# A change to a kernel

A Trainium2 kernel in raw Bass. Each change is traced through the code before it is run; then its result is given, and at the end why.

## The inputs

From the reference program:

~~~python
kernel_name = 'mk_prb_d1_jaxref_r2_949864'
_drawn_inputs = setup_inputs
def setup_inputs(seed: int=0):
    np.random.seed(seed)
    _w = jnp.asarray
    def _L0_attn_setup():
        import jax, jax.numpy as jnp
        import numpy as np
        D_MODEL = 512
        NHEAD = 16
        WIN = 128
        key = jax.random.key(seed)
        k0, k1, k2 = jax.random.split(key, 3)
        B, S = (4, 2048)
        x = jax.random.normal(k0, (B, S, D_MODEL), dtype=jnp.float32)
        Wqkv = jax.random.normal(k1, (D_MODEL, 3 * D_MODEL), dtype=jnp.float32) * 0.02
        bqkv = jnp.zeros((3 * D_MODEL,), dtype=jnp.float32)
        Wout = jax.random.normal(k2, (D_MODEL, D_MODEL), dtype=jnp.float32) * 0.02
        bout = jnp.zeros((D_MODEL,), dtype=jnp.float32)
        return {'x': x, 'Wqkv': Wqkv, 'bqkv': bqkv, 'Wout': Wout, 'bout': bout}
    _L0_attn_in = _L0_attn_setup()
    def _L0_ffn_setup():
        import jax, jax.numpy as jnp
        import numpy as np
        def _bitlinear(x, w_latent):
            scale = jax.lax.stop_gradient(jnp.clip(jnp.mean(jnp.abs(w_latent), axis=1, keepdims=True), 1e-05, None))
            tern = jnp.clip(jnp.round(w_latent / scale), -1.0, 1.0)
            w = w_latent + jax.lax.stop_gradient(tern - w_latent)
            return x @ (w * scale).T
        key = jax.random.key(seed)
        ks = jax.random.split(key, 6)
        dim, hidden, rank = (512, 2048, 16)
        B, S = (4, 2048)
        x = jax.random.normal(ks[0], (B, S, dim), dtype=jnp.float32)
        w_fc = 0.02 * jax.random.normal(ks[1], (hidden, dim), dtype=jnp.float32)
        w_proj = 0.02 * jax.random.normal(ks[2], (dim, hidden), dtype=jnp.float32)
        u = 0.02 * jax.random.normal(ks[3], (hidden, rank), dtype=jnp.float32)
        v = 0.02 * jax.random.normal(ks[4], (rank, dim), dtype=jnp.float32)
        fast_b = jax.random.normal(ks[5], (rank, rank), dtype=jnp.float32)
        gate = jnp.float32(0.05)
        return {'x': x, 'fast_b': fast_b, 'w_fc': w_fc, 'w_proj': w_proj, 'u': u, 'v': v, 'gate': gate}
    _L0_ffn_in = _L0_ffn_setup()
    _d = {'L0_attn_x': _L0_attn_in['x'], 'L0_attn_Wqkv': _L0_attn_in['Wqkv'], 'L0_attn_bqkv': _L0_attn_in['bqkv'], 'L0_attn_Wout': _L0_attn_in['Wout'], 'L0_attn_bout': _L0_attn_in['bout'], 'L0_ffn_fast_b': _L0_ffn_in['fast_b'], 'L0_ffn_w_fc': _L0_ffn_in['w_fc'], 'L0_ffn_w_proj': _L0_ffn_in['w_proj'], 'L0_ffn_u': _L0_ffn_in['u'], 'L0_ffn_v': _L0_ffn_in['v'], 'L0_ffn_gate': _L0_ffn_in['gate']}
    _x0 = _d['L0_attn_x']
    _d['L0_attn_x'] = jax.random.normal(jax.random.fold_in(jax.random.key(seed), 1), (1, 8192, 512), dtype=_x0.dtype)
    del _x0
    return _d
def setup_inputs(seed=0):
    import zlib
    import numpy as np
    out = dict(_drawn_inputs(seed))
    spreads = {'L0_attn_bqkv': (0.0, 0.8), 'L0_attn_bout': (0.0, 2.0)}
    factors = {'L0_attn_Wqkv': 30.347,
     'L0_ffn_fast_b': 8.0,
     'L0_ffn_u': 8.0,
     'L0_ffn_v': 8.0,
     'L0_attn_Wout': 6.109}
    for name, (base, spread) in spreads.items():
        noise = np.random.default_rng([zlib.crc32(name.encode()), seed]).standard_normal(out[name].shape)
        drawn = base * np.exp(spread * noise) if base else spread * noise
        out[name] = jnp.asarray(drawn.astype(out[name].dtype))
    for name, factor in factors.items():
        out[name] = (out[name] * factor).astype(out[name].dtype)
    return out
~~~

## The kernel

This version passes the check below. Parts that the changes do not touch are left out, as marked.

~~~python
from contextlib import ExitStack
import concourse.bass as bass
from concourse import mybir
F32 = mybir.dt.float32
F32R = mybir.dt.float32r
BF16 = mybir.dt.bfloat16
F16 = mybir.dt.float16
ALU = mybir.AluOpType
ACT = mybir.ActivationFunctionType
AX_X = mybir.AxisListType.X
P = 128
D = 512
DC = D // P
H = 16
DH = D // H
HC = P // DH
# ... lines 17 to 145 left out
def attention(nc, x, Wqkv, bqkv, Wout, bout, partial):
    NBLK = x.shape[0] // P
    NT = NBLK // 2
    T = 2 * P
    UNIT = 2 * HC
    STEPS = DC * UNIT
    GROUPS = STEPS // HC
    ctx = ExitStack()
    with ctx:
# ... lines 155 to 170 left out
        prepare_attention(nc, x, Wqkv, bqkv, Wout, bout, wqkv_hi, wqkv_lo, wout_hi, wout_lo, qk_bias, out_bias, ident,
                          minus_half, job_ps, [tuple(xT[:, :, half, col:col + P] for xT in (xT_hi, xT_lo))
                                               for half, col in places])
# ... lines 174 to 179 left out
        stack = [sb(f"stack{c}", [3 * DH, HC, 3, T], F32R) for c in range(DC)]
# ... lines 181 to 188 left out
        o_rcp = sb("o_rcp", [P, 2, HC], F32)
# ... lines 190 to 199 left out
        def key_runs(par, b, w0, w1):
            if par:
                return [(w0, w0 // 2, w0 % 2, w1 - w0)]
            return [(w, 1 - w // 2, w % 2, n) for w, n in ((w0, min(w1, 2) - w0), (2, w1 - 2)) if n > 0]
# ... lines 204 to 206 left out
        def pe_project_qk(bank, par, c, part):
            is_k, half = divmod(part, 2)
            col = is_k * D + c * P
            out = job_ps[:, bank, is_k * T:(is_k + 1) * T]
            for n in range(half * 6, half * 6 + 6):
# ... lines 212 to 217 left out
        def pe_project_v(bank, half, b, part):
            for n in range(part * 3, part * 3 + 3):
# ... lines 220 to 222 left out
                last = nc.tensor.matmul(job_ps[:, bank, :], a[:, k, half, b * P:(b + 1) * P], w[:, k, 2 * D:3 * D],
# ... lines 224 to 232 left out
            return ap[:, :, first:first + DH]
        with ExitStack() as pro:
            def psem(name):
                return pro.enter_context(nc.semaphore(name))
            mask_set, ones_set = psem("mask_set"), psem("ones_set")
            job_filled, hi_done, job_freed = psem("pro_job_filled"), psem("pro_hi"), psem("pro_job_freed")
            v2_done, v_done = psem("pro_v2"), psem("pro_v_done")
            block = pro.enter_context(nc.Block())
            @block.gpsimd
            def _(pool):
                nc.gpsimd.memset(mask[:, :], 0.0).then_inc(mask_set, 1)
                nc.gpsimd.memset(values[:, :, :, :, 0:1], 1.0).then_inc(ones_set, 1)
                pool.wait_ge(mask_set, 1)
                nc.gpsimd.affine_select(out=mask[:, 0:P], in_=mask[:, 0:P], compare_op=ALU.is_ge, fill=NEG,
                                        base=0, pattern=[[1, P]], channel_multiplier=-1).then_inc(mask_set, 1)
                nc.gpsimd.affine_select(out=mask[:, 2 * P:3 * P], in_=mask[:, 2 * P:3 * P], compare_op=ALU.is_ge,
                                        fill=NEG, base=0, pattern=[[-1, P]], channel_multiplier=1).then_inc(mask_set, 1)
                pool.wait_ge(job_freed, 1)
                slot = values[:, 0, 1, :, :]
                rest = v_rest[:, 0, :].rearrange("p (h d) -> p h d", h=H)
                nc.gpsimd.tensor_copy(head_columns(slot, 1 + DH), rest).then_inc(v2_done, 1)
                pool.wait_ge(v2_done, 1)
                nc.gpsimd.tensor_tensor(head_columns(slot, 1 + 2 * DH), rest, head_columns(slot, 1 + DH),
                                        ALU.subtract).then_inc(v_done, 1)
            @block.scalar
            def _(act):
                act.wait_ge(job_filled, 1)
                act.wait_ge(ones_set, 1)
                nc.scalar.copy(head_columns(values[:, 0, 1, :, :], 1),
                               job_ps[:, 0, :].rearrange("p (h d) -> p h d", h=H)).then_inc(hi_done, 1)
                act.wait_ge(job_filled, 2)
                for c in range(DC):
                    last = nc.scalar.activation(k0_parts[:, c, 0, :], job_ps[:, 1, c * P:(c + 1) * P], ACT.Identity,
                                                bias=qk_bias[:, DC + c:DC + c + 1], scale=1.0)
                last.then_inc(hi_done, 1)
            @block.vector
            def _(dve):
                dve.wait_ge(hi_done, 1)
                nc.vector.tensor_tensor(v_rest[:, 0, :].rearrange("p (h d) -> p h d", h=H),
                                        job_ps[:, 0, :].rearrange("p (h d) -> p h d", h=H),
                                        head_columns(values[:, 0, 1, :, :], 1), ALU.subtract).then_inc(job_freed, 1)
                dve.wait_ge(hi_done, 2)
                for c in range(DC):
                    nc.vector.scalar_tensor_tensor(k0_parts[:, c, 1, :], job_ps[:, 1, c * P:(c + 1) * P],
                                                   qk_bias[:, DC + c:DC + c + 1], k0_parts[:, c, 0, :].bitcast(F32),
                                                   ALU.add, ALU.subtract)
            @block.tensor
            def _(pe):
                for part in range(4):
                    last = pe_project_v(0, 1, 1, part)
                last.then_inc(job_filled, 1)
                for c in range(DC):
                    for n in range(3 * DC):
                        k, pass_ = divmod(n, 3)
                        w = wqkv_lo if pass_ == 2 else wqkv_hi
                        a = xT_lo if pass_ == 1 else xT_hi
                        last = nc.tensor.matmul(job_ps[:, 1, c * P:(c + 1) * P], w[:, k, D + c * P:D + (c + 1) * P],
                                                a[:, k, 1, P:2 * P], start=(n == 0), stop=(n == 3 * DC - 1))
                last.then_inc(job_filled, 1)
        FULL = [("qk", 2), ("qk", 3), ("out", 0), ("out", 1), ("qk", 0), ("qk", 1), ("v", 0), ("v", 1)]
        HEAD = [("qk", 0), ("qk", 1), ("v", 0), ("v", 1)]
        FIRST = [j for j in FULL if j[0] != "out"]
        LAST = FULL[:4]
        TAIL = [("out", 0), ("out", 1)]
        PARTS = STEPS // len(FULL)
        RIDERS = {5: ("oT", 3, 0), 6: ("oT", 3, 1), 16: ("oT", 0, 0), 17: ("oT", 0, 1), 22: ("oT", 1, 0),
# ... lines 299 to 305 stand in the diff
        JOB_LAG = 2
        def jobs_of(i):
            if isinstance(i, int):
                return FIRST if i == 0 else LAST if i == NT - 1 else FULL
            return FULL
        def job_at(i, s):
            n, part = divmod(s, PARTS)
            return FULL[n] if FULL[n] in jobs_of(i) else None, part
        def rider_at(i, s):
            rider = RIDERS.get(s)
            if rider and isinstance(i, int):
                if (i == 0 and rider[0:2] == ("oT", 3)) or (i == NT - 1 and rider[0] == "x"):
                    return None
            return rider
        def job_number(i, job):
            if isinstance(i, int) and i == 0:
                return len(HEAD) + FIRST.index(job)
            return (i - 1) * len(FULL) + len(HEAD) + len(FIRST) + FULL.index(job)
        def split_number(i, job):
            if isinstance(i, int) and i == 0:
                return len(HEAD) + FIRST.index(job)
            return i * len(FIRST) + len(HEAD) + FIRST.index(job)
        def bank_of(i, job):
            return FULL.index(job) % 2
        def tail_number(job):
            return job_number(NT - 1, LAST[-1]) + 1 + TAIL.index(job)
        def rider_count(i, rider):
            return STEPS * i + RIDER_STEP[rider] + 1 - TURN
        ticks = {e: sem(f"ticks_{n}") for n, e in (("dve", nc.vector.engine), ("pool", nc.gpsimd.engine),
                                                   ("sp", nc.sync.engine))}
        x_here = [sem(f"x_here{r}") for r in range(2)]
        ln_step = [sem(f"ln_step{r}") for r in range(2)]
        xn_done = sem("xn_done")
        job_filled = sem("job_filled")
        hi_done = sem("job_hi_done")
        job_freed = sem("job_freed")
        stacked = [[sem(f"stacked{h}_{r}") for r in range(2)] for h in range(HC)]
        k0_stacked = [[sem(f"k0_stacked{c}_{h}") for h in range(HC)] for c in range(DC)]
        v2_done = sem("v2_done")
        v_done = sem("v_done")
        v_carried = sem("v_carried")
        scores_done = sem("scores_done")
        neg_done = sem("neg_scores_done")
        probs_done = sem("probs_done")
        pT_done = sem("probs_transposed")
        pT_hi_done = sem("pT_hi_done")
        pT_lo_done = sem("pT_lo_done")
        pv_done = sem("pv_done")
        o_summed = sem("o_summed")
        o_done = sem("o_heads_done")
        y_here = [sem(f"y_here{b}") for b in range(2)]
        y_biased = sem("y_biased")
        y_stored = [sem(f"y_stored{b}") for b in range(2)]
        block = ctx.enter_context(nc.Block())
        def window(i, s):
            b = (s % UNIT) // HC
            first = 1 if isinstance(i, int) and i == 0 and b == 0 else b
            last = 3 if isinstance(i, int) and i == NT - 1 and b == 1 else b + 3
            return first, last
        def stack_k0(queue, c, heads):
            for h in heads:
                for row, part in enumerate((0, 0, 1)):
                    queue.dma_start(stack[c][row * DH:(row + 1) * DH, h, 2, P:2 * P].bitcast(F32),
                                    k0_parts[h * DH:(h + 1) * DH, c, part, :].bitcast(F32)
                                    ).then_inc(k0_stacked[c][h], 16)
        def where(s):
            return s // UNIT, (s % UNIT) // HC, s % HC
        def back(i, s, n):
            return (i, s - n) if s >= n else (i - 1, s - n + STEPS)
        def exists(i):
            return not (isinstance(i, int) and i < 0)
        def parity_back(par, s, n):
            return par if s >= n else 1 - par
        def tiles(eng, tile):
            tile(0, 0)
            with eng.Fori(0, (NT - 2) // 2) as pair:
                for u in range(2):
                    tile(2 * pair + 1 + u, (1 + u) % 2)
            tile(NT - 1, (NT - 1) % 2)
        assert NT % 2 == 0 and len(FULL) % 2 == 0 and len(FIRST) % 2 == 0 and len(HEAD) % 2 == 0
        @block.sync
        def _(sp):
            def stack_qk(i, par, c):
                r = c % 2
                settle(sp, ticks)
                wait(sp, scores_done, STEPS * (i - 1) + UNIT * (c + 1))
                settle(sp, ticks)
                for h in range(HC):
# ... lines 394 to 412 left out
            def tile(i, par):
                first = isinstance(i, int) and i == 0
                last = isinstance(i, int) and i == NT - 1
# ... lines 416 to 418 left out
                for c in range(2, DC):
                    if first:
                        stack_k0(sp, c, range(HC))
# ... lines 422 to 438 left out
            for b in range(2):
                load_y(NT - 1, b)
            for b in range(2):
                sp.wait_ge(job_freed, tail_number(("out", b)) + 1)
                sp.dma_start(block_rows(partial, 2 * (NT - 1) + b), y[:, b, :]).then_inc(y_stored[b], 16)
            for b in range(2):
                sp.wait_ge(x_here[b], 16 * NT)
                sp.wait_ge(y_stored[b], 16 * (NT + 1))
        @block.gpsimd
        def _(pool):
            def finish_values(parity, r, number, count):
# ... lines 450 to 454 left out
                pool.wait_ge(v2_done, count + 1)
                nc.gpsimd.tensor_tensor(head_columns(slot, 1 + 2 * DH), rest, head_columns(slot, 1 + DH),
                                        ALU.subtract).then_inc(v_done, 1)
            def normalise(i, g):
                c, b = g // 2, g % 2
                pool.wait_ge(o_summed, GROUPS * i + g + 1)
# ... lines 461 to 464 left out
                nc.gpsimd.tensor_tensor(o_heads[:, c % 2, b, :].rearrange("p (h d) -> p h d", h=HC),
                                        o_sum[:, g % 2, :].rearrange("p (h d) -> p h d", h=HC),
                                        o_rcp[:, g % 2, :].unsqueeze(2).to_broadcast([P, HC, DH]), ALU.mult
# ... lines 468 to 471 left out
            stack_k0(pool, 0, range(2, HC))
            stack_k0(pool, 1, range(HC))
            finish_values(0, 0, HEAD.index(("v", 0)), 0)
            finish_values(0, 1, HEAD.index(("v", 1)), 1)
            def tile(i, par):
                first = isinstance(i, int) and i == 0
                last = isinstance(i, int) and i == NT - 1
                for r in range(2):
                    if not last:
                        inverse_std(pool, nc, stats[:, r, :], minus_half, ln_step[r], 5 * i + 3)
                    if r == 0 and not first:
                        finish_values(par, 1, job_number(i - 1, ("v", 1)), 2 * i + 1)
                        normalise(i - 1, GROUPS - 1)
# ... lines 485 to 492 left out
                normalise(i, 6)
            tiles(pool, tile)
            normalise(NT - 1, GROUPS - 1)
            for b in range(2):
                add_bias(NT - 1, b)
        @block.scalar
        def _(act):
            def qk_hi(i, c, number, bank):
                r = c % 2
                act.wait_ge(job_filled, number + 1)
                for h in range(HC):
                    wait(act, stacked[h][r], 48 * (2 * i + c // 2))
                nc.scalar.activation(qk_parts[:, r, 0, :], job_ps[:, bank, 0:T], ACT.Identity,
                                     bias=qk_bias[:, c:c + 1], scale=1.0)
                nc.scalar.activation(qk_parts[:, r, 2, :], job_ps[:, bank, T:2 * T], ACT.Identity,
                                     bias=qk_bias[:, DC + c:DC + c + 1], scale=1.0).then_inc(hi_done, 1)
            def v1(i, parity, r, number, bank):
                act.wait_ge(job_filled, number + 1)
                wait(act, pv_done, STEPS * (i - 1))
                nc.scalar.copy(head_columns(values[:, parity, 2 + r, :, :], 1),
                               job_ps[:, bank, :].rearrange("p (h d) -> p h d", h=H)).then_inc(hi_done, 1)
            def exp(i, s):
                _, b, _ = where(s)
                w0, w1 = window(i, s)
                n, r = STEPS * i + s, s % 2
                cols = slice((w0 - b) * P, (w1 - b) * P)
                act.wait_ge(neg_done, n + 1)
                wait(act, pT_done, n - 1)
                nc.scalar.activation(probs[:, r, cols], neg_scores[:, r, cols], ACT.Exp,
                                     bias=neg_max[:, s % 4:s % 4 + 1], scale=-1.0).then_inc(probs_done, 1)
            def pT_high(i, s, par=0, rider=None):
                _, b, _ = where(s)
                w0, w1 = window(i, s)
                n, r = STEPS * i + s, s % 2
                cols = slice((w0 - b) * P, (w1 - b) * P)
                act.wait_ge(pT_done, n + 1)
                wait(act, pv_done, n - 3)
                last = nc.scalar.copy(pT_hi[:, s % 4, cols], pT_ps[:, r, cols])
                if rider:
                    last = nc.scalar.copy(rider_cells(par, rider)[0], pT_ps[:, r, RIDER_COLS])
                last.then_inc(pT_hi_done, 1)
            def job(i, par, j):
                kind, a = j
                number, bank = job_number(i, j), bank_of(i, j)
                if kind == "qk":
                    qk_hi(i + 1 if a < 2 else i, a, number, bank)
                elif kind == "v":
                    v1(i + 1, 1 - par, a, number, bank)
            def normalise_x(i, r):
                act.wait_ge(ln_step[r], 5 * i + 5)
                nc.scalar.activation(x_in[:, r, :], x_in[:, r, :], ACT.Identity,
                                     bias=stats[:, r, 3:4], scale=stats[:, r, 2:3]).then_inc(xn_done, 1)
            for c in range(2):
                qk_hi(0, c, c, c)
            for b in range(2):
                v1(0, 0, b, 2 + b, b)
            def tile(i, par):
                for s in range(STEPS):
                    exp(i, s)
                    pi, ps = back(i, s, TURN)
                    if exists(pi):
                        pT_high(pi, ps, par, rider_at(i, s))
                    j, part = job_at(i, s)
                    if j and part == PARTS - 1:
                        job(i, par, j)
# ... lines 558 to 564 stand in the diff
        def _(dve):
            def mask_scale_max(i, s):
                _, b, _ = where(s)
                w0, w1 = window(i, s)
                n, r = STEPS * i + s, s % 2
                cols = slice((w0 - b) * P, (w1 - b) * P)
                dve.wait_ge(scores_done, n + 1)
                wait(dve, probs_done, n - 1)
                settle(dve, ticks)
                nc.vector.tensor_tensor_reduce(out=neg_scores[:, r, cols], in0=score_ps[:, r, cols],
                                               in1=mask[:, cols], scale=-SCORE_SCALE, scalar=3e38, op0=ALU.add,
                                               op1=ALU.min, accum_out=neg_max[:, s % 4:s % 4 + 1]).then_inc(neg_done, 1)
            def pT_low(i, s, par=0, rider=None):
                _, b, _ = where(s)
                w0, w1 = window(i, s)
                n, r = STEPS * i + s, s % 2
                cols = slice((w0 - b) * P, (w1 - b) * P)
                dve.wait_ge(pT_hi_done, n + 1)
                last = nc.vector.tensor_tensor(pT_lo[:, s % 4, cols], pT_ps[:, r, cols], pT_hi[:, s % 4, cols],
                                               ALU.subtract)
                if rider:
                    hi, lo = rider_cells(par, rider)
                    last = nc.vector.tensor_tensor(lo, pT_ps[:, r, RIDER_COLS], hi.bitcast(F32), ALU.subtract)
                last.then_inc(pT_lo_done, 1)
            def fold(i, g):
                n, r = GROUPS * i + g, g % 2
                cols = o_ps[:, r, 0:HC * VW].rearrange("p (h w) -> p h w", h=HC)
                dve.wait_ge(pv_done, HC * (n + 1))
                wait(dve, o_done, n - 1)
                nc.vector.reciprocal(o_rcp[:, r, :].unsqueeze(2), cols[:, :, 0:1])
                nc.vector.tensor_reduce(o_sum[:, r, :].rearrange("p (h d) -> p h d", h=HC),
                                        cols[:, :, 1:VW].rearrange("p h (k d) -> p h d k", k=3),
                                        AX_X, ALU.add).then_inc(o_summed, 1)
            def qk_lo(c, hi_number, bank):
                r = c % 2
                dve.wait_ge(hi_done, hi_number + 1)
                nc.vector.scalar_tensor_tensor(qk_parts[:, r, 1, :], job_ps[:, bank, 0:T], qk_bias[:, c:c + 1],
                                               qk_parts[:, r, 0, :].bitcast(F32), ALU.add, ALU.subtract)
                nc.vector.scalar_tensor_tensor(qk_parts[:, r, 3, :], job_ps[:, bank, T:2 * T],
                                               qk_bias[:, DC + c:DC + c + 1], qk_parts[:, r, 2, :].bitcast(F32),
                                               ALU.add, ALU.subtract).then_inc(job_freed, 1)
            def v_remainder(parity, r, hi_number, bank, count):
                dve.wait_ge(hi_done, hi_number + 1)
                wait(dve, v_done, count - 1)
                nc.vector.tensor_tensor(v_rest[:, r, :].rearrange("p (h d) -> p h d", h=H),
                                        job_ps[:, bank, :].rearrange("p (h d) -> p h d", h=H),
                                        head_columns(values[:, parity, 2 + r, :, :], 1), ALU.subtract
                                        ).then_inc(job_freed, 1)
            def job(i, par, j):
                kind, a = j
                bank = bank_of(i, j)
                if kind == "qk":
                    qk_lo(a, split_number(i, j), bank)
                elif kind == "v":
                    v_remainder(1 - par, a, split_number(i, j), bank, 2 * i + 2 + a)
                else:
                    add_out(i - 1, a, job_number(i, j), bank)
            def add_out(i, b, number, bank):
                dve.wait_ge(job_filled, number + 1)
                dve.wait_ge(y_biased, 2 * i + b + 1)
                nc.vector.tensor_tensor(y[:, b, :], job_ps[:, bank, :], y[:, b, :], ALU.add).then_inc(job_freed, 1)
            def layernorm(i, r, stage):
                if stage == 0:
                    dve.wait_ge(x_here[r], 16 * (i + 1))
                    nc.vector.bn_stats(bn[:, r, :], x_in[:, r, :]).then_inc(ln_step[r], 1)
                    return
                dve.wait_ge(ln_step[r], 5 * i + (stage if stage < 3 else 4))
                if stage == 1:
                    settle(dve, ticks)
                    nc.vector.bn_aggr(stats[:, r, 0:2], bn[:, r, :]).then_inc(ln_step[r], 1)
                elif stage == 2:
                    nc.vector.tensor_scalar(stats[:, r, 1:2], stats[:, r, 1:2], EPS, None, ALU.add
                                            ).then_inc(ln_step[r], 1)
                else:
                    nc.vector.scalar_tensor_tensor(stats[:, r, 3:4], stats[:, r, 0:1], -1.0, stats[:, r, 2:3],
                                                   ALU.mult, ALU.mult).then_inc(ln_step[r], 1)
            for c in range(2):
                qk_lo(c, c, c)
            for b in range(2):
                v_remainder(0, b, 2 + b, b, b)
            def tile(i, par):
                for s in range(STEPS):
                    mask_scale_max(i, s)
                    pi, ps = back(i, s, LOW)
                    if exists(pi):
                        ri, rs = back(i, s, LOW - TURN)
                        pT_low(pi, ps, parity_back(par, s, LOW - TURN), rider_at(ri, rs))
                    gi, gs = back(i, s, FOLD)
                    if exists(gi) and gs % HC == HC - 1:
                        fold(gi, gs // HC)
                    if ("v", 0) in jobs_of(i):
                        for r, stage in LN_STEPS.get(s, ()):
                            layernorm(i, r, stage)
                    if s == CARRY_STEP and ("v", 0) in jobs_of(i):
                        dve.wait_ge(v_done, 2 * i + 2)
                        wait(dve, pv_done, STEPS * i)
                        nc.vector.tensor_copy(values[:, 1 - par, 0:2, :, :], values[:, par, 2:4, :, :]
                                              ).then_inc(v_carried, 1)
                    ji, js = back(i, s, JOB_LAG)
                    j, part = job_at(ji, js) if exists(ji) else (None, 0)
                    if j and part == PARTS - 1:
# ... lines 666 to 673 stand in the diff
                                    ALU.subtract).then_inc(pT_lo_done, 1)
            for b in range(2):
                add_out(end, b, tail_number(("out", b)), b)
        @block.tensor
        def _(pe):
            def scores(i, par, s):
                c, b, h = where(s)
                w0, w1 = window(i, s)
                n = STEPS * i + s
                if b == 0:
                    pe.wait_ge(stacked[h][c % 2], 48 * (2 * i + c // 2 + 1))
                if isinstance(i, int) and i == 0 and b == 0:
# ... lines 686 to 692 stand in the diff
                last.then_inc(scores_done, 1)
            def transpose_probs(i, s, ti=0, rider=None):
                _, b, _ = where(s)
                w0, w1 = window(i, s)
                n, r = STEPS * i + s, s % 2
                wait(pe, pT_lo_done, n - 1)
                if rider:
                    kind, c, rb = rider
                    if kind == "oT":
                        pe.wait_ge(o_done, GROUPS * (ti - 1 if c == DC - 1 else ti) + 2 * c + rb + 1)
                        in_ = o_heads[:, c % 2, rb, :]
                    else:
                        pe.wait_ge(xn_done, 2 * ti + rb + 1)
                        in_ = x_in[:, rb, c * P:(c + 1) * P]
                    nc.tensor.transpose(pT_ps[:, r, RIDER_COLS], in_, ident[:, :])
                pe.wait_ge(probs_done, n + 1)
                for w in range(w0 - b, w1 - b):
                    last = nc.tensor.transpose(pT_ps[:, r, w * P:(w + 1) * P], probs[:, r, w * P:(w + 1) * P],
                                               ident[:, :])
                last.then_inc(pT_done, 1)
            def probs_times_values(i, par, s):
                c, b, h = where(s)
                w0, w1 = window(i, s)
                n, r, g = STEPS * i + s, s % 4, s // HC
                pe.wait_ge(pT_lo_done, n + 1)
                if h == 0:
                    wait(pe, o_summed, GROUPS * i + g - 1)
                if s == 0:
                    wait(pe, v_carried, i)
                    pe.wait_ge(v_done, 2 * i + 1)
                if s == HC:
                    pe.wait_ge(v_done, 2 * i + 2)
                col = h * VW
                for w in range(w0, w1):
                    t = slice((w - b) * P, (w - b + 1) * P)
                    v = values[:, par, w, c * HC + h, :]
                    nc.tensor.matmul(o_ps[:, g % 2, col:col + VW], pT_hi[:, r, t], v,
                                     start=(w == w0), stop=False)
                    last = nc.tensor.matmul(o_ps[:, g % 2, col:col + 1 + 2 * DH], pT_lo[:, r, t], v[:, 0:1 + 2 * DH],
                                            start=False, stop=(w == w1 - 1))
                last.then_inc(pv_done, 1)
            def project_out(bank, b, part):
                for n in range(part * 3, part * 3 + 3):
                    k, pass_ = divmod(n, 3)
                    w = wout_lo if pass_ == 2 else wout_hi
                    a = oT_lo if pass_ == 1 else oT_hi
                    last = nc.tensor.matmul(job_ps[:, bank, :], a[:, k, b * P:(b + 1) * P], w[:, k, :],
                                            start=(n == 0), stop=(n == 3 * DC - 1))
                return last
            def job_part(i, par, j, part):
                kind, a = j
                number, bank = job_number(i, j), bank_of(i, j)
                if part == 0:
                    pe.wait_ge(job_freed, number - 1)
                if kind == "qk":
                    if a == 0 and part < 2:
                        pe.wait_ge(pT_lo_done, rider_count(i, ("x", 2 * part + 1, 1)))
                    last = pe_project_qk(bank, 1 - par if a < 2 else par, a, part)
                elif kind == "v":
                    last = pe_project_v(bank, 1 - par, a, part)
                else:
                    if a == 0 and part == 0:
                        pe.wait_ge(pT_lo_done, rider_count(i - 1, ("oT", 2, 1)))
                    if a == 0 and part == PARTS - 1:
                        pe.wait_ge(pT_lo_done, rider_count(i, ("oT", 3, 1)))
                    last = project_out(bank, a, part)
                if part == PARTS - 1:
                    last.then_inc(job_filled, 1)
            for c in range(2):
                for part in range(PARTS):
                    last = pe_project_qk(c, 0, c, part)
                last.then_inc(job_filled, 1)
            for b in range(2):
                pe.wait_ge(job_freed, b + 1)
                for part in range(PARTS):
                    last = pe_project_v(b, 0, b, part)
# ... lines 769 to 788 stand in the diff
            for b in range(2):
                last = nc.tensor.transpose(pT_ps[:, 0, b * P:(b + 1) * P], o_heads[:, (DC - 1) % 2, b, :], ident[:, :])
            last.then_inc(pT_done, 1)
            for b in range(2):
                pe.wait_ge(job_freed, tail_number(("out", b)) - 1)
                for part in range(PARTS):
                    if b == 0 and part == PARTS - 1:
                        pe.wait_ge(pT_lo_done, STEPS * NT + 1)
                    last = project_out(b, b, part)
                last.then_inc(job_filled, 1)
def prepare_feed_forward(nc, fast_b, w_fc, w_proj, u, v, gate, ident, fc_T, proj_T, fc_scale2, proj_scale,
                         low_in_hi, low_in_lo, low_out):
    F = w_fc.shape[0]
    FB = F // P
    R = v.shape[0]
    COLS = F // D
    UNITS = FB + DC * COLS
    BUFS = 8
    with ExitStack() as ctx:
        def sb(name, shape, dt=F32):
            return ctx.enter_context(nc.sbuf_tensor(name, shape, dt))
        def sem(name):
            return ctx.enter_context(nc.semaphore(name))
        fc_in = sb("fc_in", [P, BUFS, D])
        proj_in = sb("proj_in", [P, DC, F])
        absolute = sb("absolute", [P, F])
        abs_sum = sb("abs_sum", [P, FB + DC])
        scale = sb("scale", [P, FB + DC])
        inv_scale = sb("inv_scale", [P, FB + DC])
        neg_round = sb("neg_round", [P, 1])
        ones = sb("ones", [P, P])
        diagonal = sb("diagonal", [P, DC, P])
        gate_wide = sb("gate_wide", [P, 1])
        v_in = sb("v_in", [R, D])
        fast_T = sb("fast_T", [R, R])
        u_in = sb("u_in", [P, FB, R])
        gated_u = sb("gated_u", [P, FB, R])
        u_wide = sb("u_wide", [P, FB, 3 * DH])
        turn_ps = ctx.enter_context(nc.psum_tensor("turn_ps", [P, 4, D], F32))
        scale_ps = ctx.enter_context(nc.psum_tensor("scale_ps", [P, D], F32))
        low_ps = ctx.enter_context(nc.psum_tensor("low_ps", [P, DC * R], F32))
        fc_here = [sem(f"fc_here{n}") for n in range(BUFS)]
        proj_here = [sem(f"proj_here{n}") for n in range(DC)]
        small_here = sem("small_here")
        zeroed, ident_done, round_set, consts_set = (
            sem("f_ident_zeroed"), sem("f_ident_done"), sem("round_set"), sem("f_consts_set"))
        act_summed, proj_summed = sem("abs_summed_by_act"), sem("abs_summed_by_dve")
        scale_done, inv_done, clipped, quantised = sem("scale_done"), sem("inv_done"), sem("clipped"), sem("quantised")
        turned, copied = sem("turned"), sem("copied")
        diag_done, scale_summed, low_summed, low_hi_done, prep_done = (
            sem("diag_done"), sem("scale_summed"), sem("low_summed"), sem("low_hi_done"), sem("prep_done"))
        gated, u_done, u_turned, u_copied = sem("gated"), sem("u_done"), sem("u_turned"), sem("u_copied")
        block = ctx.enter_context(nc.Block())
        @block.sync
        def _(sp):
            for n in range(FB):
                if n >= BUFS:
                    sp.wait_ge(turned, n - BUFS + 1)
                sp.dma_start(fc_in[:, n % BUFS, :], w_fc[n * P:(n + 1) * P, :]).then_inc(fc_here[n % BUFS], 16)
                if n >= 6 and n % 3 == 0 or n == FB - 1:
                    k = min(n // 3 - 2, DC - 1)
                    sp.dma_start(proj_in[:, k, :], w_proj[k * P:(k + 1) * P, :]).then_inc(proj_here[k], 16)
        @block.gpsimd
        def _(pool):
            nc.gpsimd.memset(neg_round[:, :], -ROUND).then_inc(round_set, 1)
            identity_on_pool(pool, nc, ident, zeroed, ident_done)
# ... lines 855 to 931 left out
        def _(pe):
            pe.wait_ge(ident_done, 1)
            for n in range(UNITS):
                if n < FB:
                    blk, first, src = n, 0, fc_in[:, n % BUFS, :]
                else:
                    blk, first = FB + (n - FB) // COLS, (n - FB) % COLS * D
                    src = proj_in[:, blk - FB, :]
                pe.wait_ge(quantised, blk + 1)
# ... lines 941 to 1005 left out
def feed_forward(nc, x, partial, fast_b, w_fc, w_proj, u, v, gate, out):
# ... lines 1007 to 1009 left out
    T = NB * P
    NT = x.shape[0] // T
    LAG = 2
    assert FB % 2 == 0 and NT % 2 == 0
    with ExitStack() as ctx:
# ... lines 1015 to 1061 left out
        def tiles(eng, tile):
            tile(0, 0)
            with eng.Fori(0, (NT - 2) // 2) as pair:
                for n in range(2):
                    tile(2 * pair + 1 + n, (1 + n) % 2)
            tile(NT - 1, (NT - 1) % 2)
        def is_last(i):
            return isinstance(i, int) and i == NT - 1
        def back(i, s, n):
            return (i, s - n) if s >= n else (i - 1, s - n + FB)
        def exists(i):
            return not (isinstance(i, int) and i < 0)
        @block.sync
        def _(sp):
# ... lines 1076 to 1094 left out
            for b in range(NB):
                sp.wait_ge(y_done, NB * (NT - 1) + b + 1)
                sp.dma_start(block_rows(out, NB * (NT - 1) + b), y[:, b, :]).then_inc(stored[b], 16)
            for b in range(NB):
                sp.wait_ge(stored[b], 16 * (NT + 1))
# ... lines 1100 to 1115 left out
        def _(act):
# ... lines 1117 to 1139 left out
            def tile(i, par):
                for s in range(FB):
# ... lines 1142 to 1146 left out
                    pi, ps = back(i, s, 1)
                    if exists(pi):
# ... lines 1149 to 1158 left out
            square_hi(NT - 1, FB - 1)
        @block.vector
        def _(dve):
# ... lines 1162 to 1203 left out
            def tile(i, par):
                for s in range(FB):
# ... lines 1206 to 1210 left out
                    pi, ps = back(i, s, 1)
                    if exists(pi):
# ... lines 1213 to 1227 left out
            square_lo(NT - 1, FB - 1)
            take_down(NT - 1)
        @block.tensor
        def _(pe):
# ... lines 1232 to 1277 left out
            def tile(i, par):
                for s in range(FB):
# ... lines 1280 to 1285 left out
                    di, ds = back(i, s, LAG)
                    if exists(di):
                        down(di, ds)
            tiles(pe, tile)
            for s in range(FB - LAG, FB):
                down(NT - 1, s)
# ... lines 1292 to 1316 left out
~~~

## The check

Each version is built for the chip and then run in the instruction-level simulator with its race detector on. The run must end, and the outputs must be finite and agree with the reference within bounds. A version can fail by a data race, a semaphore race, a deadlock, NaN or inf, wrong values, a read of memory that it has not written, or a refusal by the build. The simulator fills memory that was never written with NaN and refuses most reads of bytes that still belong to an earlier tile.

## Change 1, to the kernel above

~~~diff
--- before.py
+++ after.py
@@ -299,7 +299,7 @@
                   23: ("oT", 1, 1), 30: ("oT", 2, 0), 31: ("oT", 2, 1)}
         RIDERS.update({7 + 2 * k + r: ("x", k, r) for k in range(DC) for r in range(2)})
         RIDER_STEP = {rider: step for step, rider in RIDERS.items()}
-        TURN, LOW, PV, FOLD = 1, 2, 3, 4
+        TURN, LOW, PV, FOLD = 2, 3, (5, 4), 5
         LN_STEPS = {0: [(0, 0)], 1: [(0, 1)], 2: [(0, 2), (1, 0)], 3: [(1, 1), (0, 3)], 4: [(1, 2)], 5: [(1, 3)]}
         XN_STEPS = [5, 6]
         CARRY_STEP = 18
@@ -558,7 +558,8 @@
                     if s in XN_STEPS and ("v", 0) in jobs_of(i):
                         normalise_x(i, XN_STEPS.index(s))
             tiles(act, tile)
-            pT_high(NT - 1, STEPS - 1)
+            for s in range(STEPS - TURN, STEPS):
+                pT_high(NT - 1, s)
             act.wait_ge(pT_done, STEPS * NT + 1)
             nc.scalar.copy(oT_hi[:, DC - 1, :], pT_ps[:, 0, 0:T]).then_inc(pT_hi_done, 1)
         @block.vector
@@ -666,8 +667,9 @@
                         job(ji, parity_back(par, s, JOB_LAG), j)
             tiles(dve, tile)
             end, par = NT - 1, (NT - 1) % 2
-            pT_low(end, STEPS - 2, par, rider_at(end, STEPS - 1))
-            pT_low(end, STEPS - 1)
+            for s in range(STEPS - LOW, STEPS):
+                rs = s + TURN
+                pT_low(end, s, par, rider_at(end, rs))
             fold(end, GROUPS - 1)
             dve.wait_ge(pT_hi_done, STEPS * NT + 1)
             nc.vector.tensor_tensor(oT_lo[:, DC - 1, :], pT_ps[:, 0, 0:T], oT_hi[:, DC - 1, :].bitcast(F32),
@@ -686,7 +688,7 @@
                     pe.wait_ge(k0_stacked[c][h], 48)
                 wait(pe, neg_done, n - 1)
                 keys = stack[c][:, h, 1:3, :].rearrange("p a t -> p (a t)")
-                for w, half, blk, count in key_runs(par, b, w0, w1):
+                for w, half, blk, count in sorted(key_runs(par, b, w0, w1), key=lambda run: -run[3]):
                     at = half * T + blk * P
                     last = nc.tensor.matmul(score_ps[:, s % 2, (w - b) * P:(w - b + count) * P], q_cols(par, c, h, b),
                                             keys[:, at:at + count * P], start=True, stop=True)
@@ -769,20 +771,22 @@
                 last.then_inc(job_filled, 1)
             def tile(i, par):
                 for s in range(STEPS):
-                    scores(i, par, s)
                     j, part = job_at(i, s)
                     if j:
                         job_part(i, par, j, part)
+                    scores(i, par, s)
                     pi, ps = back(i, s, TURN)
                     if exists(pi):
                         transpose_probs(pi, ps, i, rider_at(i, s))
-                    vi, vs = back(i, s, PV)
-                    if exists(vi):
-                        probs_times_values(vi, parity_back(par, s, PV), vs)
+                    for lag in PV if s % 2 else ():
+                        vi, vs = back(i, s, lag)
+                        if exists(vi):
+                            probs_times_values(vi, parity_back(par, s, lag), vs)
             tiles(pe, tile)
             end, par = NT - 1, (NT - 1) % 2
-            transpose_probs(end, STEPS - 1)
-            for s in range(STEPS - PV, STEPS):
+            for s in range(STEPS - TURN, STEPS):
+                transpose_probs(end, s)
+            for s in range(STEPS - PV[1], STEPS):
                 probs_times_values(end, par, s)
             pe.wait_ge(pT_lo_done, STEPS * NT)
             pe.wait_ge(o_done, GROUPS * NT)
~~~

### Trace

**Step 1. The hunks in order.**
- Constants: TURN 1→2, LOW 2→3, PV 3→(5, 4), FOLD 4→5. This moves the transposes (`pT_ps`), the splits (`pT_hi`, `pT_lo`), the P·V matmuls (`o_ps`) and the folds (`o_rcp`, `o_sum`, semaphore `o_summed`).
- ACT tail: one `pT_high` becomes a loop over the last TURN steps.
- DVE tail: two `pT_low` calls become a loop over the last LOW steps; `fold(end, GROUPS - 1)` after it is context.
- `scores`: the key runs are sorted longest first (`score_ps`, `keys`).
- PE tile: `job_part` goes ahead of `scores`; P·V runs in pairs on odd steps. The PE tail gets loops for the transposes and for steps from `STEPS - PV[1]`.

**Step 2. Sizes.** UNIT = 8, STEPS = 32, GROUPS = 8, PARTS = 4. With the 8192 rows of `L0_attn_x`, NT = 32.

**Step 3. Transpose and split at the new lags.** Does `pT_ps[:, r]` get overwritten early? PE transposes n at step n+2 after `wait(pe, pT_lo_done, n - 1)`, so `pT_low(n-2)` has ended. That one runs at DVE step n+1 and needs `pT_high(n-2)`, ACT step n, so the wait can be met. `exp(n)` waits `pT_done` n-1, which covers the `probs` slot of n-2; PE issues that transpose at step n, needing only exp(n-2). No cycle appears here.

**Step 4. Riders.** A rider of step s travels with n = s-2. PE and ACT use `rider_at(i, s)`. DVE at step s handles s-3 with the rider of step s-1, since LOW - TURN = 1. `rider_count` subtracts TURN, so ("oT", 3, 1) gives 32i+5, which is `pT_low` of step 4 at DVE step 7; PE asks for it at step 11. For ("x", 3, 1) the count is 32i+13, met at DVE step 15, asked at PE step 17. Both are reachable.

**Step 5. P·V pairs.** At s = 1 the lags give previous steps 28 and 29, at s = 3 steps 30 and 31, at s = 5 steps 0 and 1 of this tile. `parity_back` flips for s < lag, so `values` parity is right. At s = 31 steps 26 and 27 run, and the tail runs 28 to 31, so each step is done once and in order. `pT_hi` has four slots: `pT_high(m)` waits `pv_done` m-3, that is P·V of m-4, which PE issues by step m+1, before the transpose of m at m+2. This closes.

**Step 6. Job ahead of scores.** Part 0 at step 4k waits `job_freed, number - 1`, satisfied by the job that ended at PE step 4k-5 and is freed at DVE step 4k-3. DVE there needs scores(4k-3), already issued. The new order makes no cycle.

**Step 7. Sorted runs.** For par 0, b = 1, the runs are (1,1,1,1) and (2,0,0,2); the two-block run now goes first. Each matmul is its own group, `start=True, stop=True`, on disjoint columns. The Trainium skill's PSUM page says `first_mm` clears written bits and not data, so the finished columns stay. The TensorE page says matmuls complete in program order, so `last.then_inc(scores_done, 1)` still stands for both.

**Step 8. Folds in the steady state.** DVE folds when `gs % HC == HC - 1` with gs = s-5, so at s = 4, 8, …, 28 and at s = 0. Trips: s = 0 folds previous step 27 (group 6), s = 4 folds previous step 31 (group 7), s = 8 folds step 3 (group 0), s = 28 folds step 23 (group 5). P·V of step 31 runs at PE step 3, ahead of the fold at DVE step 4. Pool then does `normalise(i - 1, GROUPS - 1)` ahead of `inverse_std` for r = 1, which layernorm (1, 3) needs at DVE step 5: later than the fold, so it is reachable. Rider 6 at PE step 6 asks for that group too, also later.

**Step 9. Folds at the end.** Does the last tile fold all eight groups? In tile NT-1, s runs 0 to 31, so gs reaches at most 26. The qualifying gs are 3, 7, 11, 15, 19 and 23: groups 0 to 5. Step 27, group 6, would need s = 32, and there is no next tile to supply it. With FOLD = 4, s = 31 gave gs = 27, so group 6 fell inside the loop. The tail still has only `fold(end, GROUPS - 1)`, group 7. Group 6 of the last tile is never folded.

**Step 10. The counts that follow.** `o_summed` is incremented only by `fold`. After group 5 it is 8·31 + 6 = 254. Does the tail fold run? It waits `pv_done` 4·256 = 1024 and `o_done` n-1 = 254. P·V of step 28 waits `o_summed` 8·31 + 7 - 1 = 254, which is met, so all 1024 P·V steps finish. `o_done` 254 comes from normalising groups up to 5. The fold therefore runs and raises `o_summed` to 255, its final value.

**Step 11. Who waits for 256.** Pool's `normalise(i, 6)` waits `GROUPS * i + g + 1` = 255; it passes on group 7's increment and reads `o_sum[:, 0, :]`, which still holds group 4. Its `o_done` increment, if it stands among the lines left out, makes 255. Then `normalise(NT - 1, GROUPS - 1)` waits `o_summed` 256. No fold remains, so Pool stops. PE stops at `pe.wait_ge(o_done, GROUPS * NT)` = 256. ACT stops at `pT_done` STEPS·NT + 1, DVE at `pT_hi_done` STEPS·NT + 1, SP at `job_freed` for the tail outputs.

**Step 12. Anything earlier?** The stale `o_sum` read comes with an ordered old writer, group 4's fold, so it is neither unwritten nor raced. Group 7's fold writes slot 1, whose reader, group 5's normalise, is covered by `o_done` 254. The DVE tail's riders are step 31's, then steps 32 and 33, which `RIDERS.get` returns as None. The ACT tail covers steps 30 and 31, the DVE tail 29 to 31. Whether left-out lines use PV as a number cannot be seen.

**Step 13. Weighing.** The steady state holds together. The missing fold of group 6 in the last tile is certain on every schedule, and it leaves `o_summed` one short of what Pool's last normalise needs. The stale group 4 data would give wrong values too, but the outputs that use it are never finished. The forecast is a hang at the end of the attention phase.

Verdict before the run: it deadlocks (chance of passing: 3 in 100).

### Result

The version deadlocked.

~~~text
DeadlockException: Deadlock detected!
simulate(): machine quiescent with 42 timeline(s) still parked — deadlock:
  core 0 I-1094: parked on SemWait { wait: SyncWait { sync_type: semaphore, id: 175, ant_name: Some("o_summed"), wait_mode: sem_ge_imm, wait_value: Some(256), wait_reg: None }, receive_overhead_ns: 8 }
  core 0 I-2278: parked on SemWait { wait: SyncWait { sync_type: semaphore, id: 171, ant_name: Some("probs_transposed"), wait_mode: sem_ge_imm, wait_value: Some(1025), wait_reg: None }, receive_overhead_ns: 8 }
  core 0 I-3687: parked on SemWait { wait: SyncWait { sync_type: semaphore, id: 172, ant_name: Some("pT_hi_done"), wait_mode: sem_ge_imm, wait_value: Some(1025), wait_reg: None }, receive_overhead_ns: 7 }
  core 0 I-6526: parked on SemWait { wait: SyncWait { sync_type: semaphore, id: 176, ant_name: Some("o_heads_done"), wait_mode: sem_ge_imm, wait_value: Some(256), wait_reg: None }, receive_overhead_ns: 29 }
[cut]
~~~

## Trying a fix

Steps 9 to 11 found this fault. `o_summed` 256 is Pool's `normalise(NT - 1, GROUPS - 1)`; `o_heads_done` 256 is PE's tail wait; both 1025 waits follow. The message is cut. FOLD = 5 set it off; the DVE tail must supply `fold(end, GROUPS - 2)`.

~~~diff
--- before.py
+++ after.py
@@ -671,5 +671,6 @@
                 rs = s + TURN
                 pT_low(end, s, par, rider_at(end, rs))
-            fold(end, GROUPS - 1)
+            for g in range(GROUPS - 2, GROUPS):
+                fold(end, g)
             dve.wait_ge(pT_hi_done, STEPS * NT + 1)
             nc.vector.tensor_tensor(oT_lo[:, DC - 1, :], pT_ps[:, 0, 0:T], oT_hi[:, DC - 1, :].bitcast(F32),
~~~

Group 6's fold waits `pv_done` 1020 and `o_done` 253, and group 7's waits 1024 and 254. P·V of step 28 needs only group 5's fold, and `pT_high` of step 31 only P·V of step 27, so placing both folds after the `pT_low` loop adds no cycle. `o_summed` then reaches 256 and Pool reads fresh slots. The remaining risk is a left-out line tied to the old lags, or a fault in the feed-forward phase that the hang hid. Chance of passing: 90 in 100.

The patched version passed the check.

The run confirms that the missing fold of group 6 in the last tile caused the hang; the patched version was not run on a chip. It cures the fault and keeps the whole change, though `GROUPS - 2` is a literal fitting FOLD 5 to 8. In the DVE's program group 6's fold now stands after all three splits of the tail, those of steps 29 to 31. "needs only group 5's fold" omits P·V 28's `pT_lo_done`, and "only P·V of step 27" omits the `pT_done` wait of `pT_high`; DVE's `pT_low` of step 28, in the last tile's loop, and PE's transposes supply these ahead of both folds, so the conclusion stands. No run tested the sorted runs or the job order alone.

## Why change 1 failed

The deciding rule is the code's own semaphore arithmetic: among the printed lines only `fold` increments `o_summed`, so the loop and the DVE tail must together fold each group once. With FOLD = 4, s = 31 reached `gs` 27 in the last tile; that protected the tail line `fold(end, GROUPS - 1)` before the change.

A chip would hang as well: the increment does not exist, and the Trainium skill's page on debugging hangs lists unsatisfiable semaphore waits as a cause.

The trace in hindsight. The trace's verdict was right, decided by steps 9 to 11. False: step 3, "needing only exp(n-2)": the transpose of n-2 also waits `pT_lo_done` n-3 and, with a rider, `o_done` or `xn_done`. Step 6's "ended at PE step 4k-5" is also false for the jobs of tile 0 at steps 0, 4, 16 and 20, where the awaited job ended earlier; its conclusion stands. Step 11's `o_done` increment rests on left-out lines; the parked `o_heads_done` wait shows only that it stayed below 256. SP's stop is not in the printed part of the message. The patched version differs from the failing one only in the tail folds, so the lags, pairs, job order and sorted runs passed the check together; any use of `PV` in left-out lines did no harm there. Step 11's stale read of `o_sum[:, 0, :]` is gone, since group 6 is folded before group 7.

To carry over. When a pipeline lag in a tiled loop is lengthened, list which items of the last tile the loop still reaches and check that the tail issues every remaining one, then compare the final semaphore totals with the last waits.
